# A change to a kernel

A Trainium2 kernel in raw Bass. Each change is traced through the code before it is run; then its result is given, and at the end why.

## The inputs

The reference program's inputs, by name, type and shape:

~~~text
L0_attn_hidden_states: float32 [4, 512, 256]
L0_attn_in_proj_w: float32 [1344, 256]
L0_attn_conv_w: float32 [768, 4]
L0_attn_conv_b: float32 [768]
L0_attn_dt_bias: float32 [64]
L0_attn_A_log: float32 [64]
L0_attn_D: float32 [64]
L0_attn_norm_w: float32 [512]
L0_attn_out_proj_w: float32 [256, 512]
L0_ffn_w_gate_up: float32 [2048, 256]
L0_ffn_w_proj: float32 [256, 1024]
~~~

## The kernel

This version passes the check below. Parts that the changes do not touch are left out, as marked.

~~~python
from contextlib import ExitStack
import numpy as np
import concourse.bass as bass
from concourse import mybir
F32 = mybir.dt.float32
F16 = mybir.dt.float16
BF16 = mybir.dt.bfloat16
ALU = mybir.AluOpType
ACT = mybir.ActivationFunctionType
P = 128
BATCH, SEQ, DM = 4, 512, 256
TPB = SEQ // P
TILES = BATCH * TPB
DIN, HEADS, STATE, TAPS = 512, 64, 128, 4
HD = DIN // HEADS
CONV = DIN + 2 * STATE
NCH = CONV // P
CB, CC = NCH - 2, NCH - 1
PROJ = DIN + CONV + HEADS
KT = DM // P
HID = 4 * DM
HALVES = HID // 512
HT = HID // P
GROUP = 64
EPS = 1e-5
EPS32 = float(np.finfo(np.float32).eps)
SIZES = [64, 32, 16, 8, 4, 2, 1]
LV = len(SIZES)
NSEG = LV + 1
SEG_END, SEG_START = LV - 1, LV
E_ALL, E_ONE = NSEG, NSEG + 1
XS2 = 2.0 ** 11
HS2 = 2.0 ** 10
# ... lines 34 to 36 left out
NQ = KT * 2 * HALVES + HT // 2
QR = 4
ITEMS = [[("level", l) for l in range(LV)] + [("off", 0)] * (i > 0) + [("state", 0)] * (i < TPB - 1)
         for i in range(TPB)]
FLAT = [(i, kind, l) for i in range(TPB) for kind, l in ITEMS[i]]
POOL_PRE = {1, 3, 5}
N_ITEMS = len(FLAT)
def is_pre(kind, l):
    return kind == "state" or (kind == "level" and l < LV - 1)
def on_pool(kind, l):
    return kind == "level" and l in POOL_PRE
FIRST_OF = [sum(len(x) for x in ITEMS[:i]) for i in range(TPB + 1)]
PRE_AT = [sum(is_pre(k, l) for _, k, l in FLAT[:n]) for n in range(N_ITEMS + 1)]
PREP_AT = [sum(is_pre(k, l) and on_pool(k, l) for _, k, l in FLAT[:n]) for n in range(N_ITEMS + 1)]
PREV_AT = [PRE_AT[n] - PREP_AT[n] for n in range(N_ITEMS + 1)]
POST_AT = [sum(k != "state" for _, k, _ in FLAT[:n]) for n in range(N_ITEMS + 1)]
ST_AT = [sum(k == "state" for _, k, _ in FLAT[:n]) for n in range(N_ITEMS + 1)]
ITEM_OF_PRE = [n for n in range(N_ITEMS) if is_pre(FLAT[n][1], FLAT[n][2])]
# ... lines 55 to 61 stand in the diff
    seg, blk = [], []
    for s in SIZES[:-1]:
        even = (r // s) % 2 == 0
        same = k // s == r // s
# ... lines 66 to 71 left out
def build(nc, x_in, wi_in, wo_in, wf_in, cw_in, cb_in, dtb_in, alog_in, d_in, nw_in, const_in, out):
    with ExitStack() as ctx:
        def sb(name, shape, dt=F32):
            return ctx.enter_context(nc.sbuf_tensor(name, shape, dt))
        def sem(name):
            return ctx.enter_context(nc.semaphore(name))
        bank = [ctx.enter_context(nc.psum_tensor(f"bank{i}", [P, 512], F32)) for i in range(8)]
        GB, UB = bank[0], bank[1]
        SCAN = [bank[2], bank[3]]
        TB = [bank[4], bank[5]]
        MB, OB = bank[6], bank[7]
        wi = sb("wi", [P, KT, PROJ])
        wo = sb("wo", [P, DIN // P, DM])
        wq = sb("wq", [P, NQ, 512], BF16)
        groups = sb("groups", [P, P], BF16)
# ... lines 87 to 94 left out
        ident = cst[:, 0:P]
# ... lines 96 to 99 left out
        xall = sb("xall", [P, TILES, DM])
# ... lines 101 to 105 left out
        xnT = sb("xnT", [P, KT, SEQ])
        xhi = sb("xhi", [P, KT, BATCH * SEQ], F16)
        xlo = sb("xlo", [P, KT, BATCH * SEQ], F16)
        sgate = sb("sgate", [P, 2 * TPB, DIN])
# ... lines 110 to 112 left out
        xcT = sb("xcT", [P, NCH, SEQ])
        xnat = sb("xnat", [P, TPB, DIN])
# ... lines 115 to 123 left out
        expo = sb("expo", [P, 2, NSEG + 2, HEADS])
# ... lines 125 to 128 left out
        src = sb("src", [P, XR, DIN])
        res = sb("res", [P, TR, DIN])
        yacc = sb("yacc", [P, 2, DIN])
        state = sb("state", [P, DIN])
        sdec = sb("sdec", [P, DIN])
        hg = sb("hg", [P, DIN])
        hgT = sb("hgT", [P, DIN])
        sqjunk = sb("sqjunk", [P, DIN])
        hgss = sb("hgss", [P, 1])
        hgv = sb("hgv", [P, 1])
        hgr = sb("hgr", [P, 2])
        tf = sb("tf", [P, 2, 512])
        fa = sb("fa", [P, 512])
        hh = sb("hh", [P, 2, HID])
        h, hn = hh[:, 0, :], hh[:, 1, :]
        hss = sb("hss", [P, 1])
        hv = sb("hv", [P, 1])
        hr = sb("hr", [P, 1])
# ... lines 147 to 155 stand in the diff
        sout = sb("sout", [P, 2, DM])
        mout = sb("mout", [P, DM])
        names = """x0_in xr_in wi_in wo_in wf_in small_in const_in
            groups_set mhalf_set aexp aneg_set convw_half wo_scaled
# ... lines 160 to 173 left out
        def heads(ap):
            return ap.rearrange("p (h q) -> p h q", q=HD)
        def spread(ap):
            return ap.unsqueeze(2).to_broadcast([P, HEADS, HD])
        def tile_of(t):
            return t if isinstance(t, int) else bass.ds(t, 1)
        def at_tile(buf, t):
            return buf[:, t, :] if isinstance(t, int) else buf[:, bass.ds(t, 1), :].rearrange("p o n -> p (o n)")
# ... lines 182 to 211 left out
        def _(pe):
            mm = nc.tensor.matmul
            def front_a(bb):
                pe.wait_ge(s["ln_xn"], bb * TPB + TPB)
                for k in range(KT):
                    for i in range(TPB):
                        last = nc.tensor.transpose(TB[k][:, P * i:P * (i + 1)], xn[:, i, P * k:P * (k + 1)], ident)
                    last.then_inc(s["xnT_ps"], 1)
                pe.wait_ge(s["xnT_sb"], bb * KT + KT)
                for i in range(TPB):
                    for k in range(KT):
                        last = mm(MB[:, HEADS * i:HEADS * (i + 1)], xnT[:, k, P * i:P * (i + 1)],
# ... lines 224 to 257 stand in the diff
                    last = mm(MB[:, HEADS * k:HEADS * (k + 1)], segm(k), at_tile(da_all, t), start=True, stop=True)
                last.then_inc(s["seg_ps"], 1)
                mm(OB[:, 0:P], xcT[:, CB, P * i:P * (i + 1)], xcT[:, CC, P * i:P * (i + 1)], start=True, stop=True)
                mm(OB[:, P:P + HEADS], ones, at_tile(da_all, t), start=True, stop=True).then_inc(s["g_ps"], 1)
                nc.tensor.transpose(TB[1][:, 0:P], xcT[:, CB, P * i:P * (i + 1)], ident).then_inc(s["bnat_ps"], 1)
# ... lines 263 to 273 left out
            def scan_item(b, n):
# ... lines 275 to 293 left out
                        pe.wait_ge(s["g_masked"], b * TPB + i + 1)
                    lhs = gmask[:, i % 2, l, :]
                elif kind == "off":
                    lhs = xcT[:, CC, P * i:P * (i + 1)]
# ... lines 298 to 308 stand in the diff
                        last = nc.tensor.transpose(TB[g][:, P * j:P * (j + 1)], hn[:, P * c:P * (c + 1)], ident)
                    last.then_inc(s["hT_ps"], 1)
                if i < TPB - 1:
                    pe.wait_ge(s["g_masked"], t + 2)
# ... lines 313 to 315 left out
                for g in range(2):
                    pe.wait_ge(s["hlo_sb"], 2 * t + g + 1)
                    for c in range(4 * g, 4 * g + 4):
                        for half in (hhiT, hloT):
                            last = mm(OB[:, 0:DM], half[:, P * c:P * (c + 1)],
                                      wq[:, KT * 2 * HALVES + c // 2, DM * (c % 2):DM * (c % 2 + 1)],
# ... lines 322 to 349 stand in the diff
                        pe.wait_ge(s["gate_silu"], (b + 1) * TPB + TPB)
                    elif i == 3 and more:
                        pe.wait_ge(s["conv_d"], (b + 1) * NCH + NCH - 2)
# ... lines 353 to 403 stand in the diff
            sequence(BATCH - 1, False)
        @block.scalar
        def _(act):
            def run(out_ap, in_ap, func, name, **kw):
                nc.scalar.activation(out_ap, in_ap, func, **kw).then_inc(s[name], 1)
            def front_a(bb):
                for k in range(KT):
                    act.wait_ge(s["xnT_ps"], bb * KT + k + 1)
                    run(xnT[:, k, :], TB[k][:], ACT.Copy, "xnT_sb")
# ... lines 413 to 424 stand in the diff
                    act.wait_ge(s["conv_out"], bb * NCH + c - 1)
                run(ca[:, c % 2, :], bank[c % 2][:], ACT.Identity, "conv_a",
                    scale=convw[:, c, 3:4], bias=convb[:, c:c + 1])
                run(cb[:, c % 2, 1:SEQ], bank[c % 2][:, 0:SEQ - 1], ACT.Copy, "conv_b", scale=convw[:, c, 2:3])
# ... lines 429 to 448 stand in the diff
                run(expo[:, i % 2, 0:NSEG, :], MB[:].rearrange("p (k h) -> p k h", h=HEADS), ACT.Exp, "exp_done")
                act.wait_ge(s["g_ps"], t + 1)
                run(expo[:, i % 2, E_ALL, :], OB[:, P:P + HEADS], ACT.Exp, "exp_done")
# ... lines 452 to 507 stand in the diff
        @block.gpsimd
        def _(pool):
            tt = nc.gpsimd.tensor_tensor
            def rsqrt(v, r, n_var, n_rstd, count):
                pool.wait_ge(s[n_var], count)
                tt(r, v, mhalf[:, 0:v.shape[1]], ALU.pow).then_inc(s[n_rstd], 1)
            def front_a(bb):
                rsqrt(vareps[:], rstd[:], "ln_vareps", "ln_rstd", bb + 1)
# ... lines 516 to 524 stand in the diff
                if l == min(POOL_PRE):
                    pool.wait_ge(s["xdt_sb"], b * TPB + i + 1)
                    pool.wait_ge(s["exp_done"], (b * TPB + i) * 3 + 1)
                if m >= XR:
# ... lines 529 to 540 stand in the diff
                       ALU.mult).then_inc(s["y_init"], 1)
                    pool.wait_ge(s["y_init"], t + 1)
                    pres = [n for n in range(lo, hi) if is_pre(*FLAT[n][1:]) and on_pool(*FLAT[n][1:])]
                    if pres:
                        pre(b, pres.pop(0))
                    for n in range(lo, hi):
                        kind = FLAT[n][1]
                        if pres and pres[0] <= n + 2:
                            pre(b, pres.pop(0))
                        if kind == "state":
                            if i > 0:
                                pool.wait_ge(s["exp_done"], t * 3 + 2)
# ... lines 553 to 586 stand in the diff
                    tt(wpos[:, j, :], wpos[:, j, :], wscale[:, j, :], ALU.mult).then_inc(s["q_hat"], 1)
            pool.wait_ge(s["xr_in"], 16)
            with pool.Fori(0, BATCH - 1) as b:
                sequence(b, True)
            sequence(BATCH - 1, False)
        @block.vector
        def _(dve):
            v = nc.vector
            stt = v.scalar_tensor_tensor
            def front_a(bb):
# ... lines 597 to 616 left out
            def front_dt(bb):
# ... lines 618 to 637 left out
                for k in (4, 3, 2, 1):
                    chain(stt(dacc[:], dacc[:], LOG1P[k], dw[:], ALU.add, ALU.mult))
                chain(stt(dacc[:], dacc[:], LOG1P[0], dz[:], ALU.add, ALU.mult))
# ... lines 641 to 651 stand in the diff
                    sh = TAPS - 1 - tap
                    stt(ca[:, c % 2, sh:SEQ], bank[c % 2][:, 0:SEQ - sh], convw[:, c, tap:tap + 1],
                        ca[:, c % 2, sh:SEQ], ALU.mult, ALU.add).then_inc(s[name], 1)
                    if j == 0:
                        dve.wait_ge(s["conv_c"], bb * NCH + c + 1)
# ... lines 657 to 673 stand in the diff
                v.tensor_tensor(heads(xdt[:, i % 2, :]), heads(xnat[:, i, :]), spread(at_tile(dt_all, t)),
                                ALU.mult).then_inc(s["xdt_sb"], 1)
                dve.wait_ge(s["exp_done"], t * 3 + 2)
                stt(gjunk, OB[:, 0:P], 1.0, ident, ALU.mult, ALU.mult,
                    accum_out=gdiag[:, i % 2:i % 2 + 1]).then_inc(s["g_diag"], 1)
# ... lines 679 to 683 left out
            def pre(b, n):
                i, kind, l = FLAT[n]
                m = PRE_AT[n]
                e = SEG_END if kind == "state" else l
                if m >= XR:
                    dve.wait_ge(s["item_ps"], b * N_ITEMS + ITEM_OF_PRE[m - XR] + 1)
                v.tensor_tensor(heads(src[:, m % XR, :]), heads(xdt[:, i % 2, :]), spread(expo[:, i % 2, e, :]),
                                ALU.mult).then_inc(s["pre_v"], 1)
            def half(b, i, q):
                t = b * TPB + i
                dve.wait_ge(s["ffn_tanh"], t * 2 + q + 1)
# ... lines 695 to 758 stand in the diff
            dve.wait_ge(s["groups_set"], 1)
# ... lines 760 to 766 stand in the diff
            v.tensor_scalar(convw[:], convw[:], 0.5, None, ALU.mult).then_inc(s["convw_half"], 1)
# ... lines 768 to 800 stand in the diff
def kernel(**inputs):
    import concourse.bacc as _bacc
    from concourse.bass_utils import run_bass_kernel_spmd as _run
# ... lines 804 to 830 left out
~~~

## The check

Each version is built for the chip and then run in the instruction-level simulator with its race detector on. The run must end, and the outputs must be finite and agree with the reference within bounds. A version can fail by a data race, a semaphore race, a deadlock, NaN or inf, wrong values, a read of memory that it has not written, or a refusal by the build. The simulator fills memory that was never written with NaN and refuses most reads of bytes that still belong to an earlier tile.

## Change 1, to the kernel above

~~~diff
--- before.py
+++ after.py
@@ -55,7 +55,10 @@
 N_PREP, N_PREV, N_POST, N_ST = PREP_AT[-1], PREV_AT[-1], POST_AT[-1], ST_AT[-1]
 XR, TR = 3, 3
 assert PRE_AT[-1] % XR == 0 and N_ITEMS % 2 == 0
+DOWN_AFTER = 1
 GU_AFTER = 3
+MAMBA_AFTER = 4
+SIDE_AFTER = 5
 def constants():
     k = np.arange(P)[:, None]
     r = np.arange(P)[None, :]
@@ -147,9 +150,9 @@
         hhiT = sb("hhiT", [P, HID], F16)
         hloT = sb("hloT", [P, HID], F16)
         wstage = hh[:].rearrange("p a (b c) -> p (a b) c", c=512)
-        q1 = yacc[:].rearrange("p a c -> p (a c)").bitcast(BF16).rearrange("p (a b c) -> p a b c", b=2, c=512)
-        q2 = tf[:].rearrange("p a c -> p (a c)").bitcast(BF16).rearrange("p (a b c) -> p a b c", b=2, c=512)
-        wabs, wscale, wpos, wneg = q1[:, 0], q1[:, 1], q2[:, 0], q2[:, 1]
+        wabs, wscale, wpos, wneg = (
+            buf[:].rearrange("p a c -> p (a c)")[:, 0:QR * 256].bitcast(BF16).rearrange("p (b c) -> p b c", c=512)
+            for buf in (yacc, tf, src, res))
         tgate, dden, gjunk = ct, dneg, fa[:, 0:P]
         tout = sb("tout", [P, DM])
         fout = sb("fout", [P, 2, DM])
@@ -224,34 +227,26 @@
                                   wi[:, k, DIN + CONV:PROJ], start=k == 0, stop=k == KT - 1)
                 last.then_inc(s["dt_ps"], 1)
                 pe.wait_ge(s["xlo_sb"], bb * KT + KT)
-            def front_gate(bb):
-                for i in range(TPB):
-                    if i >= 2:
-                        pe.wait_ge(s["gate_silu"], bb * TPB + i - 1)
-                    for k in range(KT):
-                        last = mm(bank[i % 2][:], xnT[:, k, P * i:P * (i + 1)], wi[:, k, 0:DIN],
-                                  start=k == 0, stop=k == KT - 1)
-                    last.then_inc(s["gate_ps"], 1)
+            def front_gate(bb, i):
+                if i >= 2:
+                    pe.wait_ge(s["gate_silu"], bb * TPB + i - 1)
+                for k in range(KT):
+                    last = mm(bank[i % 2][:], xnT[:, k, P * i:P * (i + 1)], wi[:, k, 0:DIN],
+                              start=k == 0, stop=k == KT - 1)
+                last.then_inc(s["gate_ps"], 1)
             def channels(bb, c):
+                if 2 <= c < CB:
+                    pe.wait_ge(s["conv_d"], bb * NCH + c - 1)
                 for k in range(KT):
                     last = mm(bank[c % 2][:], wi[:, k, DIN + P * c:DIN + P * (c + 1)], xnT[:, k, :],
                               start=k == 0, stop=k == KT - 1)
                 last.then_inc(s["conv_ps"], 1)
-            def front_x(bb):
+            def back_x(bb, i):
+                if i >= 2:
+                    pe.wait_ge(s["xnat_sb"], bb * TPB + i - 1)
                 for c in range(NCH - 2):
-                    if c >= 2:
-                        pe.wait_ge(s["conv_d"], bb * NCH + c - 1)
-                    channels(bb, c)
-            def back(b):
-                channels(b, CB)
-                channels(b, CC)
-                pe.wait_ge(s["conv_out"], b * NCH + NCH - 2)
-                for i in range(TPB):
-                    if i >= 2:
-                        pe.wait_ge(s["xnat_sb"], b * TPB + i - 1)
-                    for c in range(NCH - 2):
-                        last = nc.tensor.transpose(TB[i % 2][:, P * c:P * (c + 1)], xcT[:, c, P * i:P * (i + 1)], ident)
-                    last.then_inc(s["xnat_ps"], 1)
+                    last = nc.tensor.transpose(TB[i % 2][:, P * c:P * (c + 1)], xcT[:, c, P * i:P * (i + 1)], ident)
+                last.then_inc(s["xnat_ps"], 1)
             def prepare(b, i):
                 t = b * TPB + i
                 for k in range(NSEG):
@@ -298,11 +293,13 @@
                 else:
                     lhs = bnat[:, i, :]
                 mm(SCAN[n % 2][:], lhs, rhs, start=True, stop=True).then_inc(s["item_ps"], 1)
-            def ffn_down(b, i):
+            def ffn_down(b, i, more):
                 t = b * TPB + i
                 pe.wait_ge(s["h_norm"], t + 1)
                 if i < TPB - 1:
                     pe.wait_ge(s["bnat_sb"], t + 2)
+                elif more:
+                    pe.wait_ge(s["xnat_sb"], t + TPB + 1)
                 for g in range(2):
                     for j in range(4):
                         c = 4 * g + j
@@ -322,28 +319,40 @@
                                       start=n == 0, stop=n == 2 * HT - 1)
                             n += 1
                 last.then_inc(s["ffn_ps"], 1)
-            def mamba_down(b, i):
+            def mamba_down(b, i, more):
                 t = b * TPB + i
                 pe.wait_ge(s["hg_sb"], t + 1)
                 for c in range(DIN // P):
                     last = nc.tensor.transpose(TB[0][:, P * c:P * (c + 1)], hg[:, P * c:P * (c + 1)], ident)
                 last.then_inc(s["hgT_ps"], 1)
                 pe.wait_ge(s["hgT_sb"], t + 1)
-                if i < TPB - 1:
+                if i < TPB - 1 or more:
                     pe.wait_ge(s["exp_done"], (t + 1) * 3 + 1)
                 else:
                     pe.wait_ge(s["mamba_out"], t)
                 for c in range(DIN // P):
                     last = mm(MB[:, 0:DM], hgT[:, P * c:P * (c + 1)], wo[:, c, :], start=c == 0, stop=c == DIN // P - 1)
                 last.then_inc(s["mamba_ps"], 1)
+            def side(bb, i, j):
+                if i == 0 and j == 0:
+                    pe.wait_ge(s["bnat_sb"], (bb - 1) * TPB + 1)
+                    pe.wait_ge(s["exp_done"], (bb - 1) * TPB * 3 + 1)
+                    front_a(bb)
+                if i > 0 and j == 0:
+                    pe.wait_ge(s["ffn_h"], ((bb - 1) * TPB + i) * 2 + 2)
+                if i == 1:
+                    front_gate(bb, j)
+                if i == 2:
+                    channels(bb, j)
+                if i == 3 and j < 2:
+                    channels(bb, CB + j)
+                if i == 3 and j >= 2:
+                    back_x(bb, 2 * (j - 2))
+                    back_x(bb, 2 * (j - 2) + 1)
             def sequence(b, more):
-                back(b)
-                pe.wait_ge(s["dt_step"], (b + 1) * 12)
-                pe.wait_ge(s["conv_out"], b * NCH + NCH)
-                pe.wait_ge(s["xnat_sb"], b * TPB + TPB)
-                prepare(b, 0)
                 for i in range(TPB):
                     t = b * TPB + i
+                    lo, hi = FIRST_OF[i], FIRST_OF[i + 1]
                     if i == 0:
                         pe.wait_ge(s["conv_d"], b * NCH + NCH)
                     elif i == 2 and more:
@@ -353,51 +362,65 @@
                     else:
                         pe.wait_ge(s["ffn_h"], t * 2)
                     gate_up(b, i, 0)
-                    for n in range(FIRST_OF[i], FIRST_OF[i + 1]):
-                        if n == FIRST_OF[i] + GU_AFTER:
+                    for n in range(lo, hi):
+                        scan_item(b, n)
+                        if n == lo + DOWN_AFTER and i > 0:
+                            ffn_down(b, i - 1, more)
+                        if n == lo + GU_AFTER:
                             gate_up(b, i, 1)
-                        scan_item(b, n)
+                        if n == lo + MAMBA_AFTER and i > 0:
+                            mamba_down(b, i - 1, more)
+                        if more and n >= lo + SIDE_AFTER and n - lo - SIDE_AFTER < 3:
+                            side(b + 1, i, n - lo - SIDE_AFTER)
+                    if more:
+                        side(b + 1, i, 3)
                     if i < TPB - 1:
                         if i == 0:
+                            pe.wait_ge(s["bnat_sb"], t + 1)
                             pe.wait_ge(s["exp_done"], t * 3 + 2)
                             pe.wait_ge(s["g_masked"], t + 1)
+                            if more:
+                                pe.wait_ge(s["dt_raw"], b + 2)
                         else:
                             pe.wait_ge(s["mamba_out"], t)
                             pe.wait_ge(s["ffn_out"], t)
-                            if i == 1 and more:
-                                pe.wait_ge(s["dt_raw"], b + 2)
                         prepare(b, i + 1)
-                    ffn_down(b, i)
-                    mamba_down(b, i)
-                    if more and i == 0:
-                        pe.wait_ge(s["mamba_out"], t + 1)
-                        front_a(b + 1)
-                    if more and i == 1:
-                        pe.wait_ge(s["ffn_h"], t * 2 + 2)
-                        front_gate(b + 1)
-                    if more and i == 2:
-                        pe.wait_ge(s["ffn_h"], t * 2 + 2)
-                        front_x(b + 1)
+                ffn_down(b, TPB - 1, more)
                 if more:
-                    pe.wait_ge(s["ffn_h"], b * 2 * TPB + 2 * TPB)
                     pe.wait_ge(s["post"], b * N_POST + N_POST)
-                    pe.wait_ge(s["mamba_out"], b * TPB + TPB)
+                    pe.wait_ge(s["mamba_out"], b * TPB + TPB - 1)
                     pe.wait_ge(s["ffn_out"], b * TPB + TPB)
+                    pe.wait_ge(s["conv_out"], (b + 2) * NCH)
+                    pe.wait_ge(s["dt_step"], (b + 2) * 12)
+                    prepare(b + 1, 0)
+                mamba_down(b, TPB - 1, more)
             pe.wait_ge(s["const_in"], 16)
             pe.wait_ge(s["wi_in"], 16)
             front_a(0)
-            front_gate(0)
+            for i in range(TPB):
+                front_gate(0, i)
             pe.wait_ge(s["gate_silu"], TPB)
-            front_x(0)
-            pe.wait_ge(s["groups_set"], 4)
-            with pe.Fori(0, NQ // 2) as r:
-                for j in range(2):
-                    pe.wait_ge(s["q_abs"], r * 2 + j + 1)
-                    mm(SCAN[j][:], groups[:], wabs[:, j, :], start=True, stop=True).then_inc(s["q_sum"], 1)
-                pe.wait_ge(s["q_scale"], r * 2 + 2)
+            for c in range(NCH):
+                if c == CB:
+                    pe.wait_ge(s["conv_d"], NCH - 2)
+                channels(0, c)
+            pe.wait_ge(s["conv_out"], NCH - 2)
+            for i in range(TPB):
+                back_x(0, i)
+            pe.wait_ge(s["groups_set"], 3)
+            with pe.Fori(0, NQ // QR) as r:
+                for j in range(QR):
+                    pe.wait_ge(s["q_abs"], r * QR + j + 1)
+                    if j >= 2:
+                        pe.wait_ge(s["q_scale"], r * QR + j - 1)
+                    mm(SCAN[j % 2][:], groups[:], wabs[:, j, :], start=True, stop=True).then_inc(s["q_sum"], 1)
+                pe.wait_ge(s["q_scale"], r * QR + QR)
+            pe.wait_ge(s["dt_raw"], 1)
+            pe.wait_ge(s["xnat_sb"], TPB)
+            pe.wait_ge(s["conv_out"], NCH)
+            pe.wait_ge(s["dt_step"], 12)
+            prepare(0, 0)
             pe.wait_ge(s["q_done"], NQ)
-            pe.wait_ge(s["conv_d"], NCH - 2)
-            pe.wait_ge(s["dt_raw"], 1)
             pe.wait_ge(s["wo_scaled"], DIN // P)
             with pe.Fori(0, BATCH - 1) as b:
                 sequence(b, True)
@@ -413,12 +436,11 @@
                     run(tokens(xhi, k, bb * SEQ, SEQ), TB[k][:], ACT.Copy, "xhi_sb", scale=XS2)
                 act.wait_ge(s["dt_neg"], bb + 1)
                 run(dexp[:], dneg[:], ACT.Exp, "dt_exp")
-            def front_gate(bb):
-                for i in range(TPB):
-                    act.wait_ge(s["gate_ps"], bb * TPB + i + 1)
-                    if i >= 2:
-                        act.wait_ge(s["gate_silu"], bb * TPB + i - 1)
-                    run(tgate[:, i % 2, :], bank[i % 2][:], ACT.Tanh, "gate_tanh", scale=0.5)
+            def front_gate(bb, i):
+                act.wait_ge(s["gate_ps"], bb * TPB + i + 1)
+                if i >= 2:
+                    act.wait_ge(s["gate_silu"], bb * TPB + i - 1)
+                run(tgate[:, i % 2, :], bank[i % 2][:], ACT.Tanh, "gate_tanh", scale=0.5)
             def taps(bb, c):
                 act.wait_ge(s["conv_ps"], bb * NCH + c + 1)
                 if c >= 2:
@@ -429,20 +451,9 @@
             def conv_tanh(bb, c):
                 act.wait_ge(s["conv_e"], bb * NCH + c + 1)
                 run(ct[:, c % 2, :], ca[:, c % 2, :], ACT.Tanh, "conv_tanh")
-            def front_x(bb):
-                for c in range(NCH - 2):
-                    taps(bb, c)
-                    if c >= 1:
-                        conv_tanh(bb, c - 1)
-                conv_tanh(bb, NCH - 3)
-            def back(b):
-                taps(b, CB)
-                taps(b, CC)
-                conv_tanh(b, CB)
-                conv_tanh(b, CC)
-                for i in range(TPB):
-                    act.wait_ge(s["xnat_ps"], b * TPB + i + 1)
-                    run(xnat[:, i, :], TB[i % 2][:], ACT.Copy, "xnat_sb")
+            def back_x(bb, i):
+                act.wait_ge(s["xnat_ps"], bb * TPB + i + 1)
+                run(xnat[:, i, :], TB[i % 2][:], ACT.Copy, "xnat_sb")
             def prepare(b, i):
                 t = b * TPB + i
                 act.wait_ge(s["seg_ps"], t + 1)
@@ -452,56 +463,104 @@
                 run(expo[:, i % 2, E_ONE, :], at_tile(da_all, t), ACT.Exp, "exp_done")
                 act.wait_ge(s["bnat_ps"], t + 1)
                 run(bnat[:, i, :], TB[1][:, 0:P], ACT.Copy, "bnat_sb")
+            def half(b, i, q):
+                t = b * TPB + i
+                act.wait_ge(s["gu_ps"], t * 2 + q + 1)
+                run(tf[:, q, :], GB[:], ACT.Tanh, "ffn_tanh", scale=0.5 / XS2)
+            def norm_h(b, i):
+                t = b * TPB + i
+                act.wait_ge(s["ffn_h"], t * 2 + 2)
+                run(hn, h, ACT.Square, "h_sumsq", accum_out=hss[:])
+                act.wait_ge(s["h_sumsq"], t + 1)
+                k = 2.0 * XS2 * XS2 / HS2
+                run(hv[:], hss[:], ACT.Copy, "h_var", scale=k * k / HID / (2 * XS2 * XS2) ** 2,
+                    bias=EPS32 * k * k)
+            def scale_h(b, i):
+                t = b * TPB + i
+                act.wait_ge(s["h_rstd"], t + 1)
+                run(hn, h, ACT.Copy, "h_norm", scale=hr[:])
+            def split_h(b, i):
+                t = b * TPB + i
+                for g in range(2):
+                    act.wait_ge(s["hT_ps"], t * 2 + g + 1)
+                    run(hhiT[:, 512 * g:512 * (g + 1)], TB[g][:], ACT.Copy, "hhi_sb")
+            def norm_y(b, i):
+                t = b * TPB + i
+                act.wait_ge(s["hg_sb"], t + 1)
+                run(sqjunk[:], hg[:], ACT.Square, "hg_sumsq", accum_out=hgss[:])
+                act.wait_ge(s["hg_sumsq"], t + 1)
+                k = 4.0 * HS2
+                run(hgv[:], hgss[:], ACT.Copy, "hg_var", scale=k * k / DIN / 4.0, bias=EPS * k * k)
+            def out_tanh(b, i):
+                act.wait_ge(s["ffn_ps"], b * TPB + i + 1)
+                run(tout[:], OB[:, 0:DM], ACT.Tanh, "out_tanh", scale=0.5 / HS2)
+            def turn_y(b, i):
+                act.wait_ge(s["hgT_ps"], b * TPB + i + 1)
+                run(hgT[:], TB[0][:], ACT.Copy, "hgT_sb")
+            def side(bb, i, j):
+                if i == 0 and j == 0:
+                    front_a(bb)
+                if i == 1:
+                    front_gate(bb, j)
+                if i == 2:
+                    taps(bb, j)
+                    if j > 0:
+                        conv_tanh(bb, j - 1)
+                    if j == 3:
+                        conv_tanh(bb, j)
+                if i == 3 and j < 2:
+                    taps(bb, CB + j)
+                if i == 3 and j >= 2:
+                    conv_tanh(bb, CB + j - 2)
+                    if j == 2:
+                        act.wait_ge(s["y_init"], bb * TPB)
+                    back_x(bb, 2 * (j - 2))
+                    back_x(bb, 2 * (j - 2) + 1)
             def sequence(b, more):
-                back(b)
-                prepare(b, 0)
                 for i in range(TPB):
-                    t = b * TPB + i
-                    for q in range(2):
-                        act.wait_ge(s["gu_ps"], t * 2 + q + 1)
-                        run(tf[:, q, :], GB[:], ACT.Tanh, "ffn_tanh", scale=0.5 / XS2)
-                    act.wait_ge(s["ffn_h"], t * 2 + 2)
-                    run(hn, h, ACT.Square, "h_sumsq", accum_out=hss[:])
-                    act.wait_ge(s["h_sumsq"], t + 1)
-                    k = 2.0 * XS2 * XS2 / HS2
-                    run(hv[:], hss[:], ACT.Copy, "h_var", scale=k * k / HID / (2 * XS2 * XS2) ** 2,
-                        bias=EPS32 * k * k)
-                    act.wait_ge(s["h_rstd"], t + 1)
-                    run(hn, h, ACT.Copy, "h_norm", scale=hr[:])
+                    half(b, i, 0)
+                    if i > 0:
+                        split_h(b, i - 1)
+                        norm_y(b, i - 1)
+                    half(b, i, 1)
+                    if i > 0:
+                        out_tanh(b, i - 1)
+                        turn_y(b, i - 1)
+                    for j in range(4):
+                        if more:
+                            side(b + 1, i, j)
+                        if j == 1:
+                            norm_h(b, i)
+                        if j == 2:
+                            scale_h(b, i)
                     if i < TPB - 1:
                         prepare(b, i + 1)
-                    for g in range(2):
-                        act.wait_ge(s["hT_ps"], t * 2 + g + 1)
-                        run(hhiT[:, 512 * g:512 * (g + 1)], TB[g][:], ACT.Copy, "hhi_sb")
-                    act.wait_ge(s["hg_sb"], t + 1)
-                    run(sqjunk[:], hg[:], ACT.Square, "hg_sumsq", accum_out=hgss[:])
-                    act.wait_ge(s["hg_sumsq"], t + 1)
-                    k = 4.0 * HS2
-                    run(hgv[:], hgss[:], ACT.Copy, "hg_var", scale=k * k / DIN / 4.0, bias=EPS * k * k)
-                    act.wait_ge(s["hgT_ps"], t + 1)
-                    run(hgT[:], TB[0][:], ACT.Copy, "hgT_sb")
-                    act.wait_ge(s["ffn_ps"], t + 1)
-                    run(tout[:], OB[:, 0:DM], ACT.Tanh, "out_tanh", scale=0.5 / HS2)
-                    if more and i == 0:
-                        front_a(b + 1)
-                    if more and i == 1:
-                        front_gate(b + 1)
-                    if more and i == 2:
-                        front_x(b + 1)
+                split_h(b, TPB - 1)
+                out_tanh(b, TPB - 1)
+                if more:
+                    prepare(b + 1, 0)
+                norm_y(b, TPB - 1)
+                turn_y(b, TPB - 1)
             act.wait_ge(s["small_in"], 16 * 6)
             run(aneg[:], aneg[:], ACT.Exp, "aexp")
             front_a(0)
-            front_gate(0)
+            for i in range(TPB):
+                front_gate(0, i)
             act.wait_ge(s["convw_half"], 2)
-            front_x(0)
+            for c in range(NCH):
+                taps(0, c)
+                if c >= 1:
+                    conv_tanh(0, c - 1)
+            conv_tanh(0, NCH - 1)
+            for i in range(TPB):
+                back_x(0, i)
             with act.Fori(0, NQ // QR) as r:
                 act.wait_ge(s["wf_in"], r * 16 + 16)
                 for j in range(QR):
                     run(at_tile(wq, r * QR + j), wstage[:, j, :], ACT.Copy, "q_cast")
-                    if j >= 2:
-                        act.wait_ge(s["q_sum"], r * QR + j - 1)
-                    run(wabs[:, j % 2, :], wstage[:, j, :], ACT.Abs, "q_abs")
+                    run(wabs[:, j, :], wstage[:, j, :], ACT.Abs, "q_abs")
                 act.wait_ge(s["q_sum"], r * QR + QR)
+            prepare(0, 0)
             with act.Fori(0, BATCH - 1) as b:
                 sequence(b, True)
             sequence(BATCH - 1, False)
@@ -516,9 +575,6 @@
             def conv_add(bb, c):
                 pool.wait_ge(s["conv_d"], bb * NCH + c + 1)
                 tt(ca[:, c % 2, 1:SEQ], ca[:, c % 2, 1:SEQ], cb[:, c % 2, 1:SEQ], ALU.add).then_inc(s["conv_e"], 1)
-            def front_x(bb):
-                for c in range(NCH - 2):
-                    conv_add(bb, c)
             def pre(b, n):
                 i, kind, l = FLAT[n]
                 m = PRE_AT[n]
@@ -529,12 +585,33 @@
                     pool.wait_ge(s["item_ps"], b * N_ITEMS + ITEM_OF_PRE[m - XR] + 1)
                 tt(heads(src[:, m % XR, :]), heads(xdt[:, i % 2, :]), spread(expo[:, i % 2, l, :]),
                    ALU.mult).then_inc(s["pre_p"], 1)
+            def gate_y(b, i):
+                t = b * TPB + i
+                pool.wait_ge(s["y_add"], b * N_POST + POST_AT[FIRST_OF[i + 1]])
+                pool.wait_ge(s["gate_silu"], t + 1)
+                tt(hg[:], yacc[:, i % 2, :], at_tile(sgate, (b % 2) * TPB + i), ALU.mult).then_inc(s["hg_sb"], 1)
+            def norm_y(b, i):
+                rsqrt(hgv[:], hgr[:, i % 2:i % 2 + 1], "hg_var", "hg_rstd", b * TPB + i + 1)
+            def join(b, i):
+                t = b * TPB + i
+                pool.wait_ge(s["mamba_out"], t + 1)
+                pool.wait_ge(s["ffn_out"], t + 1)
+                tt(mout[:], sout[:, i % 2, :], fout[:, i % 2, :], ALU.mult).then_inc(s["out_prod"], 1)
+                pool.wait_ge(s["out_prod"], t + 1)
+                tt(at_tile(xall, t), at_tile(xall, t), mout[:], ALU.add).then_inc(s["out_ready"], 1)
+            def side(bb, i, j):
+                if i == 2:
+                    conv_add(bb, j)
+                if i == 3 and j < 2:
+                    conv_add(bb, CB + j)
             def sequence(b, more):
-                conv_add(b, CB)
-                conv_add(b, CC)
                 for i in range(TPB):
                     t = b * TPB + i
                     lo, hi = FIRST_OF[i], FIRST_OF[i + 1]
+                    if i > 0:
+                        gate_y(b, i - 1)
+                    if more and i == 0:
+                        front_a(b + 1)
                     pool.wait_ge(s["coef_sb"], t + 1)
                     pool.wait_ge(s["xnat_sb"], t + 1)
                     tt(heads(yacc[:, i % 2, :]), heads(xnat[:, i, :]), spread(coef[:, i % 2, :]),
@@ -553,34 +630,34 @@
                                 pool.wait_ge(s["state_new"], b * N_ST + i)
                                 tt(heads(sdec[:]), heads(state[:]), spread(expo[:, i % 2, E_ALL, :]),
                                    ALU.mult).then_inc(s["state_decay"], 1)
-                            continue
-                        r = POST_AT[n]
-                        pool.wait_ge(s["post"], b * N_POST + r + 1)
-                        if n > lo:
-                            pool.wait_ge(s["y_add"], b * N_POST + r)
-                        tt(yacc[:, i % 2, :], yacc[:, i % 2, :], res[:, r % TR, :], ALU.add).then_inc(s["y_add"], 1)
-                        if n == lo + GU_AFTER + 2:
+                        else:
+                            r = POST_AT[n]
+                            pool.wait_ge(s["post"], b * N_POST + r + 1)
+                            if n > lo:
+                                pool.wait_ge(s["y_add"], b * N_POST + r)
+                            tt(yacc[:, i % 2, :], yacc[:, i % 2, :], res[:, r % TR, :], ALU.add)\
+                                .then_inc(s["y_add"], 1)
+                        if n == lo + 1 and i > 0:
+                            norm_y(b, i - 1)
+                        if n == lo + 6 and i > 0:
+                            join(b, i - 1)
+                        if more and n >= lo + SIDE_AFTER and n - lo - SIDE_AFTER < 3:
+                            side(b + 1, i, n - lo - SIDE_AFTER)
+                        if n == lo + SIDE_AFTER + 1:
                             rsqrt(hv[:], hr[:], "h_var", "h_rstd", t + 1)
-                    pool.wait_ge(s["y_add"], b * N_POST + POST_AT[hi])
-                    pool.wait_ge(s["gate_silu"], t + 1)
-                    tt(hg[:], yacc[:, i % 2, :], at_tile(sgate, (b % 2) * TPB + i), ALU.mult).then_inc(s["hg_sb"], 1)
-                    rsqrt(hgv[:], hgr[:, i % 2:i % 2 + 1], "hg_var", "hg_rstd", t + 1)
-                    pool.wait_ge(s["mamba_out"], t + 1)
-                    pool.wait_ge(s["ffn_out"], t + 1)
-                    tt(mout[:], sout[:, i % 2, :], fout[:, i % 2, :], ALU.mult).then_inc(s["out_prod"], 1)
-                    pool.wait_ge(s["out_prod"], t + 1)
-                    tt(at_tile(xall, t), at_tile(xall, t), mout[:], ALU.add).then_inc(s["out_ready"], 1)
-                    if more and i == 0:
-                        front_a(b + 1)
-                    if more and i == 2:
-                        front_x(b + 1)
+                    if more:
+                        side(b + 1, i, 3)
+                gate_y(b, TPB - 1)
+                norm_y(b, TPB - 1)
+                join(b, TPB - 1)
             nc.gpsimd.memset(mhalf[:], -0.5).then_inc(s["mhalf_set"], 1)
             pool.wait_ge(s["mhalf_set"], 1)
             front_a(0)
-            front_x(0)
-            with pool.Fori(0, NQ // 2) as r:
-                for j in range(2):
-                    c = r * 2 + j
+            for c in range(NCH):
+                conv_add(0, c)
+            with pool.Fori(0, NQ // QR) as r:
+                for j in range(QR):
+                    c = r * QR + j
                     pool.wait_ge(s["q_neg"], c + 1)
                     tt(wpos[:, j, :], wpos[:, j, :], wneg[:, j, :], ALU.subtract).then_inc(s["q_dir"], 1)
                     pool.wait_ge(s["q_dir"], c + 1)
@@ -641,11 +718,10 @@
                 chain(stt(at_tiles(dt_all, bb * TPB, TPB), dtraw[:], 0.0, dacc[:], ALU.max, ALU.add))
                 chain(v.tensor_tensor(at_tiles(da_all, bb * TPB, TPB), at_tiles(dt_all, bb * TPB, TPB),
                                       aneg[:].unsqueeze(1).to_broadcast([P, TPB, HEADS]), ALU.mult))
-            def front_gate(bb):
-                for i in range(TPB):
-                    dve.wait_ge(s["gate_tanh"], bb * TPB + i + 1)
-                    stt(at_tile(sgate, (bb % 2) * TPB + i), tgate[:, i % 2, :], 1.0, bank[i % 2][:],
-                        ALU.add, ALU.mult).then_inc(s["gate_silu"], 1)
+            def front_gate(bb, i):
+                dve.wait_ge(s["gate_tanh"], bb * TPB + i + 1)
+                stt(at_tile(sgate, (bb % 2) * TPB + i), tgate[:, i % 2, :], 1.0, bank[i % 2][:],
+                    ALU.add, ALU.mult).then_inc(s["gate_silu"], 1)
             def conv_taps(bb, c):
                 dve.wait_ge(s["conv_b"], bb * NCH + c + 1)
                 for j, (tap, name) in enumerate(((1, "conv_c"), (0, "conv_d"))):
@@ -657,17 +733,6 @@
             def conv_silu(bb, c):
                 dve.wait_ge(s["conv_tanh"], bb * NCH + c + 1)
                 stt(xcT[:, c, :], ct[:, c % 2, :], 1.0, ca[:, c % 2, :], ALU.add, ALU.mult).then_inc(s["conv_out"], 1)
-            def front_x(bb):
-                for c in range(NCH - 2):
-                    conv_taps(bb, c)
-                    if c >= 1:
-                        conv_silu(bb, c - 1)
-                conv_silu(bb, NCH - 3)
-            def back(b):
-                conv_taps(b, CB)
-                conv_taps(b, CC)
-                conv_silu(b, CB)
-                conv_silu(b, CC)
             def prepare(b, i):
                 t = b * TPB + i
                 dve.wait_ge(s["xnat_sb"], t + 1)
@@ -695,64 +760,88 @@
                 stt(fa[:], tf[:, q, :], 1.0, GB[:], ALU.add, ALU.mult).then_inc(s["ffn_a"], 1)
                 dve.wait_ge(s["ffn_a"], t * 2 + q + 1)
                 v.tensor_tensor(h[:, 512 * q:512 * (q + 1)], fa[:], UB[:], ALU.mult).then_inc(s["ffn_h"], 1)
-            def scan(b, i):
-                t = b * TPB + i
-                lo, hi = FIRST_OF[i], FIRST_OF[i + 1]
-                pres = [n for n in range(lo, hi) if is_pre(*FLAT[n][1:]) and not on_pool(*FLAT[n][1:])]
-                dve.wait_ge(s["xdt_sb"], t + 1)
-                dve.wait_ge(s["exp_done"], t * 3 + 3)
-                while pres and pres[0] <= lo + 1:
-                    pre(b, pres.pop(0))
-                half(b, i, 0)
-                for n in range(lo, hi):
-                    kind, l = FLAT[n][1:]
-                    if n == lo + GU_AFTER:
-                        half(b, i, 1)
-                    if pres and pres[0] <= n + 2:
-                        pre(b, pres.pop(0))
-                    dve.wait_ge(s["item_ps"], b * N_ITEMS + n + 1)
-                    if kind == "state":
-                        if i == 0:
-                            v.tensor_copy(state[:], SCAN[n % 2][:]).then_inc(s["state_new"], 1)
-                        else:
-                            dve.wait_ge(s["state_decay"], b * (N_ST - 1) + i)
-                            v.tensor_tensor(state[:], SCAN[n % 2][:], sdec[:], ALU.add).then_inc(s["state_new"], 1)
-                        continue
-                    e = SEG_START if kind == "off" else (E_ONE if l == LV - 1 else l)
-                    r = POST_AT[n]
-                    if r >= TR:
-                        dve.wait_ge(s["y_add"], b * N_POST + r - TR + 1)
-                    v.tensor_tensor(heads(res[:, r % TR, :]), heads(SCAN[n % 2][:]), spread(expo[:, i % 2, e, :]),
-                                    ALU.mult).then_inc(s["post"], 1)
-            def finish(b, i):
+            def split_h(b, i):
                 t = b * TPB + i
                 for g in range(2):
                     dve.wait_ge(s["hhi_sb"], t * 2 + g + 1)
                     v.tensor_tensor(hloT[:, 512 * g:512 * (g + 1)], TB[g][:], hhiT[:, 512 * g:512 * (g + 1)],
                                     ALU.subtract).then_inc(s["hlo_sb"], 1)
-                dve.wait_ge(s["mamba_ps"], t + 1)
-                dve.wait_ge(s["hg_rstd"], t + 1)
+            def ffn_out(b, i):
+                t = b * TPB + i
+                dve.wait_ge(s["out_tanh"], t + 1)
                 if i >= 2:
                     dve.wait_ge(s["out_prod"], t - 1)
+                stt(fout[:, i % 2, :], tout[:], 1.0, OB[:, 0:DM], ALU.add, ALU.mult).then_inc(s["ffn_out"], 1)
+            def mamba_out(b, i):
+                t = b * TPB + i
+                dve.wait_ge(s["hg_rstd"], t + 1)
+                dve.wait_ge(s["mamba_ps"], t + 1)
                 v.tensor_scalar(sout[:, i % 2, :], MB[:, 0:DM], hgr[:, i % 2:i % 2 + 1], None,
                                 ALU.mult).then_inc(s["mamba_out"], 1)
-                dve.wait_ge(s["out_tanh"], t + 1)
-                stt(fout[:, i % 2, :], tout[:], 1.0, OB[:, 0:DM], ALU.add, ALU.mult).then_inc(s["ffn_out"], 1)
+            def side(bb, i, j):
+                if i == 0 and j == 0:
+                    front_dt(bb)
+                if i == 1:
+                    front_gate(bb, j)
+                if i == 2:
+                    conv_taps(bb, j)
+                    if j > 0:
+                        conv_silu(bb, j - 1)
+                    if j == 3:
+                        conv_silu(bb, j)
+                if i == 3 and j < 2:
+                    conv_taps(bb, CB + j)
+                if i == 3 and j >= 2:
+                    conv_silu(bb, CB + j - 2)
             def sequence(b, more):
-                back(b)
-                prepare(b, 0)
                 for i in range(TPB):
-                    scan(b, i)
+                    t = b * TPB + i
+                    lo, hi = FIRST_OF[i], FIRST_OF[i + 1]
+                    pres = [n for n in range(lo, hi) if is_pre(*FLAT[n][1:]) and not on_pool(*FLAT[n][1:])]
+                    dve.wait_ge(s["xdt_sb"], t + 1)
+                    dve.wait_ge(s["exp_done"], t * 3 + 3)
+                    while pres and pres[0] <= lo + 1:
+                        pre(b, pres.pop(0))
+                    if more and i == 0:
+                        front_a(b + 1)
+                    if i > 0:
+                        dve.wait_ge(s["h_norm"], t)
+                    half(b, i, 0)
+                    for n in range(lo, hi):
+                        kind, l = FLAT[n][1:]
+                        if pres and pres[0] <= n + 2:
+                            pre(b, pres.pop(0))
+                        dve.wait_ge(s["item_ps"], b * N_ITEMS + n + 1)
+                        if kind == "state" and i == 0:
+                            v.tensor_copy(state[:], SCAN[n % 2][:]).then_inc(s["state_new"], 1)
+                        elif kind == "state":
+                            dve.wait_ge(s["state_decay"], b * (N_ST - 1) + i)
+                            v.tensor_tensor(state[:], SCAN[n % 2][:], sdec[:], ALU.add).then_inc(s["state_new"], 1)
+                        else:
+                            e = SEG_START if kind == "off" else (E_ONE if l == LV - 1 else l)
+                            r = POST_AT[n]
+                            if r >= TR:
+                                dve.wait_ge(s["y_add"], b * N_POST + r - TR + 1)
+                            v.tensor_tensor(heads(res[:, r % TR, :]), heads(SCAN[n % 2][:]),
+                                            spread(expo[:, i % 2, e, :]), ALU.mult).then_inc(s["post"], 1)
+                        if n == lo + DOWN_AFTER and i > 0:
+                            split_h(b, i - 1)
+                        if n == lo + GU_AFTER:
+                            half(b, i, 1)
+                        if n == lo + MAMBA_AFTER + 1 and i > 0:
+                            ffn_out(b, i - 1)
+                            mamba_out(b, i - 1)
+                        if more and n >= lo + SIDE_AFTER and n - lo - SIDE_AFTER < 3:
+                            side(b + 1, i, n - lo - SIDE_AFTER)
+                    if more:
+                        side(b + 1, i, 3)
                     if i < TPB - 1:
                         prepare(b, i + 1)
-                    finish(b, i)
-                    if more and i == 0:
-                        front_a(b + 1)
-                        front_dt(b + 1)
-                    if more and i == 1:
-                        front_gate(b + 1)
-                    if more and i == 2:
-                        front_x(b + 1)
+                split_h(b, TPB - 1)
+                ffn_out(b, TPB - 1)
+                if more:
+                    prepare(b + 1, 0)
+                mamba_out(b, TPB - 1)
             dve.wait_ge(s["x0_in"], 16)
             front_a(0)
             v.memset(groups[:], 0.0).then_inc(s["groups_set"], 1)
@@ -760,7 +849,6 @@
             for g in range(P // GROUP):
                 at = slice(GROUP * g, GROUP * (g + 1))
                 v.memset(groups[at, at], 1.0).then_inc(s["groups_set"], 1)
-            v.memset(mout[:, 0:1], 0.0).then_inc(s["groups_set"], 1)
             dve.wait_ge(s["small_in"], 16 * 6)
             dve.wait_ge(s["aexp"], 1)
             v.tensor_scalar(aneg[:], aneg[:], -1.0, None, ALU.mult).then_inc(s["aneg_set"], 1)
@@ -768,33 +856,41 @@
             v.tensor_scalar(convb[:], convb[:], 0.5, None, ALU.mult).then_inc(s["convw_half"], 1)
             dve.wait_ge(s["convw_half"], 2)
             front_dt(0)
-            front_gate(0)
-            front_x(0)
+            for i in range(TPB):
+                front_gate(0, i)
+            for c in range(NCH):
+                conv_taps(0, c)
+                if c >= 1:
+                    conv_silu(0, c - 1)
+            conv_silu(0, NCH - 1)
             above = 0.5 * (1.0 + 2.0 ** -8)
             def quant_rest(c, j):
                 dve.wait_ge(s["q_hat"], c + 1)
                 v.tensor_tensor(wpos[:, j, :], wpos[:, j, :], at_tile(wq, c), ALU.subtract).then_inc(s["q_diff"], 1)
                 dve.wait_ge(s["q_diff"], c + 1)
                 v.tensor_tensor(at_tile(wq, c), at_tile(wq, c), wpos[:, j, :], ALU.add).then_inc(s["q_done"], 1)
-            with dve.Fori(0, NQ // 2) as r:
-                for j in range(2):
-                    c = r * 2 + j
-                    dve.wait_ge(s["q_sum"], c + 1)
-                    dve.wait_ge(s["q_cast"], c + 1)
-                    v.tensor_scalar(wscale[:, j, :], SCAN[j][:], 1.0 / GROUP, 1e-8, ALU.mult, ALU.max)\
-                        .then_inc(s["q_scale"], 1)
-                    dve.wait_ge(s["q_scale"], c + 1)
-                    stt(wpos[:, j, :], wscale[:, j, :], above, at_tile(wq, c), ALU.mult, ALU.is_lt)\
-                        .then_inc(s["q_pos"], 1)
-                    stt(wneg[:, j, :], wscale[:, j, :], -above, at_tile(wq, c), ALU.mult, ALU.is_gt)\
-                        .then_inc(s["q_neg"], 1)
-                for j in range(2):
-                    quant_rest(r * 2 + j, j)
-                dve.wait_ge(s["q_done"], r * 2 + 2)
+            def quant_signs(c, j):
+                dve.wait_ge(s["q_sum"], c + 1)
+                v.tensor_scalar(wscale[:, j, :], SCAN[j % 2][:], 1.0 / GROUP, 1e-8, ALU.mult, ALU.max)\
+                    .then_inc(s["q_scale"], 1)
+                dve.wait_ge(s["q_scale"], c + 1)
+                stt(wpos[:, j, :], wscale[:, j, :], above, at_tile(wq, c), ALU.mult, ALU.is_lt)\
+                    .then_inc(s["q_pos"], 1)
+                stt(wneg[:, j, :], wscale[:, j, :], -above, at_tile(wq, c), ALU.mult, ALU.is_gt)\
+                    .then_inc(s["q_neg"], 1)
+            with dve.Fori(0, NQ // QR) as r:
+                for j in range(QR):
+                    quant_signs(r * QR + j, j)
+                    if j >= 2:
+                        quant_rest(r * QR + j - 2, j - 2)
+                for j in range(QR - 2, QR):
+                    quant_rest(r * QR + j, j)
+                dve.wait_ge(s["q_done"], r * QR + QR)
             dve.wait_ge(s["wo_in"], 16)
             for c in range(DIN // P):
                 v.tensor_scalar(wo[:, c, :], wo[:, c, :], normw[:, c:c + 1], None, ALU.mult).then_inc(s["wo_scaled"], 1)
             dve.wait_ge(s["xr_in"], 16)
+            prepare(0, 0)
             with dve.Fori(0, BATCH - 1) as b:
                 sequence(b, True)
             sequence(BATCH - 1, False)
~~~

### Trace

1. The hunks in order.
- Constants: `DOWN_AFTER`, `MAMBA_AFTER`, `SIDE_AFTER` are added.
- Quantizer buffers: `wabs, wscale, wpos, wneg` move to views of yacc, tf, src, res, with four slots each.
- PE: `front_gate` and `back_x` become single steps, and `channels` gains the `conv_d` wait. `ffn_down(i-1)` and `mamba_down(i-1)` move into tile i, `side` spreads the next batch's front, and `prepare(b+1, 0)` moves to the end of `sequence`. The quantizer loop runs by QR.
- ACT: the same reshaping, split into `half`, `norm_h`, `scale_h`, `split_h`, `norm_y`, `out_tanh`, `turn_y`.
- Pool: `gate_y`, `norm_y`, `join`, `side`, and a QR loop.
- DVE: the same; the fourth `groups_set` increment and the `q_cast` wait go.

2. Sizes. NCH=6, CB=4, CC=5, NQ=12, so there are 3 rounds of 4. Tiles have 8, 9, 9, 8 items (N_ITEMS=34), with 27 pres and 31 posts. `QR*256`=1024 fp32 is 2048 bf16, four slots of 512. yacc and tf hold 1024 and src and res hold 1536, so the views fit. No buffer grows.

3. Quantizer. Does `mm(SCAN[j % 2]...)` overwrite sums not yet read? For j=2 it waits `q_scale` ≥ 4r+1 and for j=3 ≥ 4r+2, each the reader of the same bank; the round ends at 4r+4. wabs slot j is rewritten only after ACT's `q_sum` ≥ 4r+4. wscale, wpos and wneg are rewritten after DVE's `q_done` ≥ 4r+4, which follows Pool's `q_hat`. `groups_set` now reaches 3 (one memset, two blocks), and PE waits for 3.

4. `q_cast` wait removed: is wq[c] written when the compares read it? ACT issues `q_cast` before `q_abs` of the same c, PE waits `q_abs`, and DVE waits `q_sum`. The Trainium skill states that ScalarE's queue is strict FIFO, and the kept code already reads `ca` (written by `conv_a`) after waiting only `conv_b`. The chain carries it.

5. Aliases after the loop. Pool has no `q_done` wait before writing yacc and src. Its `front_a(1)` waits for `ln_vareps` 2, which DVE issues after its quantizer loop, and `y_init` waits `coef_sb`. ACT writes tf after `gu_ps`, which PE issues after `q_done` 12. `prepare(0,0)` writes none of the four buffers in its printed lines.

6. Prologue convolution. PE c=2,3 wait `conv_d` 1,2; c=4 waits 4, which frees both banks for c=4 and 5. ACT `taps(c)` waits `conv_out` c-1, so ca, cb and ct slots of c-2 are consumed. `conv_tanh(c-1)` after `taps(c)` matches DVE's `conv_taps(c)`, `conv_silu(c-1)`, so no cycle forms. `back_x` follows `conv_out` 4, and `prepare(0,0)` follows `dt_raw`, `xnat_sb` 4, `conv_out` 6 and `dt_step` 12.

7. Tile 1, by hand. PE: gate_up(0), items 0, 1, ffn_down(0), items 2, 3, gate_up(1), item 4, mamba_down(0), item 5, side. `ffn_down(0)` needs `h_norm` (ACT, tile 0), then `hlo_sb`. DVE reaches `split_h(0)` after item 1, already issued, and needs `hhi_sb`; ACT gives that after `half(1,0)`. Pool's `pre` for level 3 comes at n=lo+1 before `norm_y(0)`. `hgT_sb` follows ACT `half(1,1)`, whose `gu_ps` precedes mamba_down. DVE does `ffn_out`, `mamba_out` at lo+5 and Pool joins at lo+6; DVE's post 6 needs only y_add through post 3. No cycle.

8. h: for i > 0 DVE waits `h_norm` ≥ t before `half(b,i,0)`. hn: `norm_h(i)` follows `split_h(i-1)`, hence `hT_ps`. hg: `gate_y(i)` follows `join(i-1)`, hence `mamba_out` and `hg_rstd`. hgv: ACT's `norm_y(i)` waits `hg_sb`, which Pool issues after its rsqrt for i-1. hr is rewritten only after a new `h_var`, behind `scale_h` on ACT.

9. Tile 0 side, TB and MB. TB[1] is freed by `bnat_sb`, TB[0] by `hgT_sb` of the last tile. `front_a(bb)` overwrites MB, but `mamba_out(b-1,3)` now runs after `prepare(b,0)`. Is its read over? DVE issues it before the new batch's pres, and PE's items consume DVE's src pres before item 5. The actual `pre_v` wait lies in left-out lines. The printed `gate_up(b,0,1)` at lo+3 and DVE's halves do not contradict it.

10. DVE `front_a(b+1)` now stands before `half(b,0,0)`, while PE's `front_a` stands after item lo+5. If DVE's body waited for `xhi_sb`, this would deadlock. Lines 597 to 616 and 618 to 637 are left out, so where `xlo_sb` is produced cannot be settled; the printed waits (`ln_vareps`, `ln_xn`) need no PE work.

11. Tile 2 side. PE's `side` waits `ffn_h` 2t+2 before `channels`. ACT j=2 `taps(2)` needs `conv_out` of c=0: DVE does it at j=1, after Pool's `conv_add(0)` at lo+5 and ACT's `conv_tanh(0)`. Pool's `h_var` wait at lo+6 follows its `conv_add(1)`, and ACT's `norm_h` follows j=1. This closes.

12. Tile 3 side, the dropped `conv_out` wait before `back_x`. PE reads xcT 0..3 at j=2. At j=0 it waited `ffn_h` 2t+2, incremented by DVE's `half(b,3,1)`, behind `conv_silu(bb,3)` of tile 2 on a strict FIFO. Does the new CC overwrite the "off" operand? DVE writes CC at j=3, after `item_ps` of lo+7, the "off" item; CB was last read in `prepare(b,3)`. xnat is guarded by `y_init` ≥ 4bb; that follows `coef_sb`, and the DVE `xdt` line stands ahead of the `gdiag` line, though the coef lines are left out.

13. Batch end. `ffn_down(3)` waits `xnat_sb` t+5=4b+8, so all four transposes have left TB. Its OB wait against `ffn_out(2)` would stand in left-out lines 313 to 315. `prepare(b+1,0)` waits `ffn_out` 4b+4 (OB) and `mamba_out` 4b+3 (MB). `mamba_down(3)` waits `exp_done` (t+1)*3+1, which ACT now issues before `turn_y`. DVE ends with prepare then `mamba_out`, in agreement. In the last batch the branch takes `mamba_out` t.

14. res and src restart at slot 0 (31 mod 3 = 1): DVE's first post of the next batch follows `mamba_out(3)`, whose `mamba_ps` comes after `hg_sb`, after every y_add. Pool's first src write follows its `join(3)`.

15. Weighing. No printed line shows a fault. The riskiest new access is PE's `back_x` reading xcT without a `conv_out` wait, closed by `pe.wait_ge(s["ffn_h"], ((bb - 1) * TPB + i) * 2 + 2)`. The leftover doubt is a deadlock through DVE's unseen `front_a`. The forecast is a pass.

Verdict before the run: it passes the check (chance of passing: 80 in 100).

### Result

The version passed the check.

## Why change 1 passed

A near version deadlocked:

~~~text
DeadlockException: Deadlock detected!
simulate(): machine quiescent with 12 timeline(s) still parked — deadlock:
  Core 0: ACT waits for PL, PL waits for DVE, DVE waits for ACT.
  The program has branches, so an instruction said to be still to come may never run.
  Core 0: ACT is stuck at I-1666 (Activation, kernel.py:431): h_rstd (Sem173) is 2 and must be >= 3. PL I-2004 (TensorTensor, kernel.py:572) adds 1 on each pass of its loop, and PL is stuck in that loop at I-2218; 7 more instructions would add to it.
[cut]
~~~

From that version to this one:

~~~diff
--- before.py
+++ after.py
@@ -644,7 +644,8 @@
                         if more and n >= lo + SIDE_AFTER and n - lo - SIDE_AFTER < 3:
                             side(b + 1, i, n - lo - SIDE_AFTER)
+                        if n == lo + SIDE_AFTER + 1:
+                            rsqrt(hv[:], hr[:], "h_var", "h_rstd", t + 1)
                     if more:
                         side(b + 1, i, 3)
-                    rsqrt(hv[:], hr[:], "h_var", "h_rstd", t + 1)
                 gate_y(b, TPB - 1)
                 norm_y(b, TPB - 1)
~~~

The place most easily broken is Pool's `rsqrt(hv[:], hr[:], "h_var", "h_rstd", t + 1)` in tile 2. ACT runs `side` 0, `side` 1, `norm_h`, `side` 2, `scale_h`, `side` 3. Its `scale_h` waits `h_rstd` ≥ t + 1, and only afterwards does `side` 3 issue `taps(bb, 3)`. So the rsqrt must come before Pool waits on channel 3.

`if n == lo + SIDE_AFTER + 1:` puts it at lo + 6, after `conv_add(bb, 1)` and before `conv_add(bb, 2)`. It needs only `h_var`, from `norm_h`; ACT's `side` 2 needs `conv_e` through channel 1, already issued.

The near version put the rsqrt after `side(b + 1, i, 3)`. In tile 2 Pool then waits in `conv_add(bb, 3)` for `conv_d`, DVE's `conv_taps(bb, 3)` waits for `conv_b`, and ACT cannot issue that before `scale_h`. The message shows the ring ACT, PL, DVE, with `h_rstd` at 2 and 3 required: t = 2. Pool's and DVE's exact waits are likely these; the printed message does not name them. Pool's `side` does nothing in tiles 0 and 1, which agrees with the two increments. The rule, from code and message: each engine's in-order program must not put a producer behind a wait that depends on its consumer.

On a chip. No chip run of this version is shown, and a pass in the simulator leaves that open.

The trace in hindsight. The forecast was right. Step 11 decided it, but only in part: it placed Pool's `h_var` wait after `conv_add(1)` and ACT's `norm_h` after j=1. It did not follow `scale_h` and `h_rstd` against ACT's `taps(bb, 3)`, the edge on which the near version deadlocked, and step 15 named another access as riskiest. The counts recompute: 34 items, 27 pres, 31 posts, 12 quantizer chunks in 3 rounds, `xnat_sb` 4b+8.

Steps 9, 10 and 13, and the coef part of 12, rested on left-out lines. The pass settles, in the simulator, the doubts about DVE's early `front_a`, the MB reuse and the OB reuse.

To carry over. When side work is interleaved into several engines' in-order programs, write out each engine's order around every cross-engine handoff, and check that a producer such as the `h_rstd` rsqrt stands before any wait whose chain leads back through its consumer.
